# A change to a kernel

A Trainium2 kernel in raw Bass. Each change is traced through the code before it is run; then its result is given, and at the end why.

## The inputs

From the reference program:

~~~python
kernel_name = 'mk_cond_resid_d2_seqx_r2_319e91'
~~~

The reference program's inputs, by name, type and shape:

~~~text
x: float32 [8, 512, 2048]
itok_B_6_15: int32 [8]
itok_B_0_23: int32 [8]
L0_cond_base_weight: float32 [2048, 2048]
L0_cond_base_bias: float32 [2048]
L0_cond_lora_A_w: float32 [32, 16, 2048]
L0_cond_lora_B_w: float32 [32, 2048, 16]
L1_cond_W: float32 [2048, 2048]
L1_cond_b: float32 [2048]
L1_cond_lora_As: float32 [32, 2048, 16]
L1_cond_lora_Bs: float32 [32, 16, 2048]
~~~

## The kernel

This version passes the check below. Parts that the changes do not touch are left out, as marked.

~~~python
import concourse.bass as bass
from concourse import mybir
from contextlib import ExitStack
P = 128
PRODUCTS = (
    ("M5", ((0, 0), (0, 1)), +1, ((1, 1),), 0, (((0, 0), -1), ((0, 1), +1))),
    ("M3", ((0, 0),), 0, ((0, 1), (1, 1)), -1, (((0, 1), +1), ((1, 1), +1))),
    ("M2", ((1, 0), (1, 1)), +1, ((0, 0),), 0, (((1, 0), +1), ((1, 1), -1))),
    ("M4", ((1, 1),), 0, ((1, 0), (0, 0)), -1, (((0, 0), +1), ((1, 0), +1))),
    ("M1", ((0, 0), (1, 1)), +1, ((0, 0), (1, 1)), +1, (((0, 0), +1), ((1, 1), +1))),
    ("M7", ((0, 1), (1, 1)), -1, ((1, 0), (1, 1)), +1, (((0, 0), +1),)),
    ("M6", ((1, 0), (0, 0)), -1, ((0, 0), (0, 1)), +1, (((1, 1), +1),)),
)
NPROD = len(PRODUCTS)
M5, M3, M2, M4, M1, M7, M6 = range(NPROD)
UP = {M3: (1, 0, +1), M4: (0, 1, +1), M7: (0, 2, -1), M6: (1, 2, +1)}
# ... lines 17 to 19 left out
for late, early in ((M4, M3), (M6, M7)):
    for table in (UP_AFTER, B_SPLIT_AT, B_LOAD_AT):
        table[late] = table[early]
# ... lines 23 to 27 left out
def two_layer_lora_kernel(nc, x_t, ids0, ids1, w0_t, w1_t, bias0, bias1,
                          lora_a0, lora_a1, lora_b0, lora_b1, out_t):
    fp32, f32r, i32 = mybir.dt.float32, mybir.dt.float32r, mybir.dt.int32
# ... lines 31 to 33 left out
    BATCH, KT, _, T = x_t.shape
    MT = w0_t.shape[0]
    DIM = KT * P
    SLOTS, RANK, _ = lora_b0.shape
    MH = MT // 2
    KH = KT // 2
    KS = KH // 2
    SW = KS * P
    R2 = 2 * RANK
    QUADS = P // R2
    TT = T // P
    STEPS = MH * 2
    RAW = 4
    RAW2 = 3
    RING = 3
    XRING = 10
    XS = 3
    BANKS = 4
    B_PLACES = 4
    assert KT == MT and MH == 8 and KH == 8 and BATCH * RANK == P and R2 == 32 and TT == 4
    PRE = MT * P // (2 * T)
    NPL = PRE + BATCH // 2
# ... lines 56 to 58 left out
    PAIRS = [(2 * mp + mm, h) for mp in range(MH // 2) for h in range(2) for mm in range(2)]
    FOURS = [(4 * mq + mm, h) for mq in range(MH // 4) for h in range(2) for mm in range(4)]
    def order(q):
        return PAIRS if q == 0 else FOURS
    def freed(q, h):
        return max(j for j, (_, hh) in enumerate(order(q)) if hh == h)
# ... lines 65 to 70 left out
        pl, i = divmod(q, NPROD)
# ... lines 72 to 75 left out
    for i, pr in enumerate(PRODUCTS):
        for u, (blk, sign) in enumerate(pr[5]):
# ... lines 78 to 92 left out
        pl, i = divmod(q, NPROD)
        return ((pl - PRE) * len(UPS) + UPS.index(i)) * MH + m
    def b_units_at(g, table):
        out = []
        for q in (g // STEPS, g // STEPS + 1):
            if PRE * NPROD <= q < NQ and q % NPROD in UP:
                out += [(q, m) for m in range(MH) if q * STEPS + table[q % NPROD][m] == g]
# ... lines 100 to 113 left out
        pl, i = divmod(q, NPROD)
# ... lines 115 to 130 left out
    PARTS = [(pair, mg, at) for pair, ats in TURN_AT for mg, at in zip((0, 2, 1, 3), ats)]
    NPART = len(PARTS)
    PART_OF = {p[:2]: n for n, p in enumerate(PARTS)}
    PARTS_AT = {g: [n for n, p in enumerate(PARTS) if p[2] == g] for g in range(-1, STEPS)}
    PIN, PRAW = 4, 4
    PART_G_AT = [max(at + 2, 1) if n < NPART - 2 else at + 3 for n, (_, _, at) in enumerate(PARTS)]
    PART_ENDS = {max(n for n, p in enumerate(PARTS) if p[0] == pair): pair for pair, _, _ in PARTS}
# ... lines 138 to 149 left out
    with ctx:
# ... lines 151 to 156 left out
        def sem(name):
            return ctx.enter_context(nc.semaphore(name))
# ... lines 159 to 161 left out
        ag_t = nc.dram_tensor("ag_t", (BATCH, P, KT * RANK), fp32).ap()
        pb_t = nc.dram_tensor("pb_t", (3, BATCH, R2, DIM // 2), fp32).ap()
# ... lines 164 to 171 left out
        w_raw = sb("w_raw", [P, RAW, SW])
        w_second = sb("w_second", [P, RAW2, SW])
        w_hi = sb("w_hi", [P, RING, KS, P], f32r)
        w_lo = sb("w_lo", [P, RING, KS, P], f32r)
        a_split = sb("a_split", [P, KH, QUADS, R2], f32r)
        a_raw = sb("a_raw", [P, 2, KT, RANK])
        b_raw = sb("b_raw", [P, 2, P])
        b_split = sb("b_split", [P, 2, P], f32r)
        h_split = sb("h_split", [P, 2, T], f32r)
        q_half = sb("q_half", [P, T // 2])
# ... lines 182 to 184 left out
        h_bias = sb("h_bias", [P, BATCH])
        ids = sb("ids", [1, 2, BATCH], i32)
        def over(name, shape, dt, first, byte=0):
            return nc.alloc_sbuf_tensor_at(name, shape, dt, offset=home[first] + byte)
        K1 = 1024
        a_lo = over("a_lo", [P, KH, P], f32r, "a_raw")
        c_acc = over("c_acc", [P, 2, T], fp32, "h_split")
        b_half0 = over("b_half0", [P, KH * P], fp32, "a_raw")
        b_half1 = over("b_half1", [P, KH * P], fp32, "a_split")
        a1_raw = over("a1_raw", [P, BATCH, KT, RANK], fp32, "x_in", 16 * K1)
        b0_rows = over("b0_rows", [P, DIM], fp32, "c_out", 24 * K1)
        b0t_raw = over("b0t_raw", [P, KT, P], fp32, "c_out", 4 * K1)
        b0t_pair = over("b0t_pair", [P, 2, KT * (P + 2) + 32], f32r, "c_out", 12 * K1)
        b0t_lo, b0t_hi = (b0t_pair[:, i, 0:KT * (P + 2)].rearrange("p (k n) -> p k n", n=P + 2) for i in range(2))
        mask = over("mask", [P, P], fp32, "xop_hi", 18 * K1)
        e_bd = over("e_bd", [P, P], fp32, "xop_hi", 18 * K1 + 512)
        e_hi = over("e_hi", [P, P], f32r, "xop_hi", 19 * K1)
        e_lo = over("e_lo", [P, P], f32r, "xop_hi", 19 * K1 + 512)
        e_col = over("e_col", [P, 1], fp32, "q_half")
        b1_rows = over("b1_rows", [P, DIM], fp32, "x_in", 24 * K1)
        b1_hi = over("b1_hi", [P, DIM], f32r, "c_out", 4 * K1)
        b1_lo = over("b1_lo", [P, DIM], f32r, "x_in", 16 * K1)
        q_rows = over("q_rows", [P, DIM], fp32, "c_out", 24 * K1)
        qd_rows = over("qd_rows", [P, DIM // 2], fp32, "c_out", 12 * K1)
        b1d_rows = over("b1d_rows", [P, DIM // 2], fp32, "xop_lo", 16 * K1)
        a1_hi = over("a1_hi", [P, KT, BATCH, RANK], f32r, "x_in", 32 * K1)
        a1_lo = over("a1_lo", [P, KT, BATCH, RANK], f32r, "x_in", 40 * K1)
        w0_part = over("w0_part", [P, PIN, 4, 2 * P], fp32, "x_in")
        v_part = over("v_part", [P, PRAW, 2, SW], fp32, "c_out", 32 * K1)
        vp_hi = over("vp_hi", [P, 2, 2, SW], f32r, "c_out", 48 * K1)
        vp_lo = over("vp_lo", [P, 2, 2, SW], f32r, "c_out", 56 * K1)
        g_row = [over("g_row0", [P, T], fp32, "h_split"), over("g_row1", [P, T], fp32, "w_second", 4 * K1),
                 over("g_row2", [P, T], fp32, "w_second"), over("g_row3", [P, T], fp32, "w_second", 2 * K1)]
        ag = over("ag", [P, BATCH, KT, RANK], fp32, "c_out", 32 * K1)
        x_pre = over("x_pre", [P, 4, TT, KH, P], fp32, "x_in")
        c_pre = over("c_pre", [P, 4, TT, KH, P], fp32, "c_out")
# ... lines 221 to 226 stand in the diff
        t_bank = x_sum[0:2]
        part_bank = [acc[2], x_sum[2]]
        part_g = acc[3]
        ident_made = sem("ident_made")
        mask_made = sem("mask_made")
        h_bias_zero = sem("h_bias_zero")
        b0_loaded = sem("b0_loaded")
        b1_loaded = sem("b1_loaded")
        a1_loaded = sem("a1_loaded")
        t_filled = sem("t_filled")
        t_copied = sem("t_copied")
# ... lines 238 to 260 left out
        part_stored = [sem(f"part_stored{i}") for i in range(PRAW)]
        vp_hi_ready = sem("vp_hi_ready")
        vp_lo_ready = sem("vp_lo_ready")
        gp_done = sem("gp_done")
        gp_copied = sem("gp_copied")
# ... lines 266 to 271 stand in the diff
        w_summed = sem("w_summed")
        w_hi_ready = sem("w_hi_ready")
        w_lo_ready = sem("w_lo_ready")
        x_loaded = [sem(f"x_loaded{b}") for b in range(4)]
        u_diag_added = sem("u_diag_added")
# ... lines 277 to 284 left out
        a_pre_summed = sem("a_pre_summed")
# ... lines 286 to 305 left out
        def block_no(half, th):
            return half * 2 + th
        def as_tiles(ap):
            return ap.rearrange("p (o n) -> p o n", o=TT)
# ... lines 310 to 317 left out
        def x_tile(q, which, k):
            dh, th = PRODUCTS[q % NPROD][3][which]
            return x_of(q // NPROD, block_no(dh, th), k)
        def b_home(bu):
            n = bu % B_PLACES
# ... lines 323 to 332 stand in the diff
            return (pl * 2 + (1 - th) + 1) * TT
        def c_diag_count(blk, m):
            return ((0, 1), (0, 0), (1, 0), (1, 1)).index(blk) * TT + m % TT + 1
        U_DIAG_AT = {(0, M5, 10): (0, 1), (0, M3, 1): (0, 0), (0, M6, 3): (1, 1), (1, M2, 2): (1, 0)}
# ... lines 337 to 344 left out
        def slot_free_step(n):
            q, k = divmod(n, KH)
            return q * STEPS + freed(q, k // KS) + 1
# ... lines 348 to 353 left out
        def a_copies(v, which):
            half = a_half(v) if v % 2 else 1 - a_half(v)
            return (a_raw[:, which, half * KH:(half + 1) * KH, :].rearrange("p k (o r) -> p k o r", o=1)
                    .broadcast_to([P, KH, QUADS, RANK]))
# ... lines 358 to 373 left out
        def quarters_at(g, table):
            out = []
            for q in (g // STEPS - 1, g // STEPS):
                pl, i = divmod(q, NPROD)
                if 0 <= pl < PRE and i in table:
                    out += [(pl * 2 + 1 - DOWN[i][0], e) for e, at in enumerate(table[i]) if q * STEPS + at == g]
# ... lines 380 to 384 left out
        def q_home(u, e):
            at = q_place(u, e)
            return q_acc[:, at - 1, :] if at else q_half[:, :]
        def wait_all_stored(eng, units):
            for place in range(3):
                eng.wait_ge(p_stored[place], q_uses(place, units, 0) * 16)
# ... lines 391 to 395 left out
        def scale_at(g):
            q, j = divmod(g, STEPS)
            pl, i = divmod(q, NPROD)
            for n, (_, at, slots) in enumerate(C_ADD[pl] if pl < PRE else ()):
# ... lines 400 to 407 left out
        def _(sp):
            def load_part(n):
# ... lines 410 to 412 left out
                sp.dma_start(w0_part[:, n % PIN, :, :],
                             w0_t[mg * KS:(mg + 1) * KS, :, 2 * pair * P:(2 * pair + 2) * P].rearrange("m p n -> p m n")
                             ).then_inc(part_loaded[n % PIN], 16)
            def store_part(n):
                pair, mg, _ = PARTS[n]
                sp.wait_ge(part_copied, 2 * n + 2)
                sp.dma_start(v_t[2 * pair:2 * pair + 2, :, mg * SW:(mg + 1) * SW].rearrange("d p n -> p d n"),
                             v_part[:, n % PRAW, :, :]).then_inc(part_stored[n % PRAW], 16)
            def adapter_of(layer, b):
                return sp.value_load(ids[0:1, layer, b:b + 1], min_val=0, max_val=SLOTS - 1)
            def load_w(s):
# ... lines 424 to 438 left out
                oh, dh = PRODUCTS[i][1][0]
                col = (dh * KH + h * KS) * P
                sp.dma_start(w_raw[:, r, :], w_t[oh * MH + m, :, col:col + SW]).then_inc(wa_loaded[r], 16)
            def load_x(pl, half, th, k):
                b = block_no(half, th)
# ... lines 444 to 451 stand in the diff
            def load_a_pre(v):
                sp.wait_ge(down_done, v)
                if v == 1:
                    sp.wait_ge(b0t_stored, 16)
                half = a_half(v) if v % 2 else 0
                n = KH * P
                sp.dma_start(b_half0[:, :], b0t_t[:, half * n:(half + 1) * n]).then_inc(a_pre_loaded, 16)
                if v % 2 == 0:
                    sp.dma_start(b_half1[:, :], b0t_t[:, n:]).then_inc(a_pre_loaded, 16)
            def load_a(u):
# ... lines 462 to 468 left out
                sp.dma_start(a_raw[:, 0, :, :], lora_a0[bass.ds(adapter_of(0, b), 1), :, :]
                             .rearrange("o p (k r) -> (o p) k r", r=RANK)).then_inc(a_loaded, 16)
                sp.dma_start(a_raw[:, 1, :, :], ag_t[b, :, :].rearrange("p (k r) -> p k r", r=RANK)
                             ).then_inc(a_loaded, 16)
            def load_b(q, m):
                pl, i = divmod(q, NPROD)
                bu = b_unit(q, m)
                th, rows, _ = UP[i]
                if bu == 0:
# ... lines 478 to 480 left out
                    sp.wait_ge(b1_stored, BATCH * 16)
                if bu >= B_PLACES:
                    sp.wait_ge(b_lo_ready, bu - B_PLACES + 1)
                sp.dma_start(b_home(bu),
                             pb_t[rows, 2 * (pl - PRE) + th:2 * (pl - PRE) + th + 1, :, m * P:(m + 1) * P]
                             .broadcast_to([QUADS, R2, P])).then_inc(b_loaded[bu % B_PLACES], 16)
# ... lines 487 to 508 left out
            def store_p(u, e):
# ... lines 510 to 515 left out
                else:
                    dst = pb_t[2 if diff else pl, :, 0:RANK, col:col + T // 2]
                sp.dma_start(dst, q_home(u, e)).then_inc(p_stored[q_place(u, e)], 16)
            def store(q, m):
                pl, i = divmod(q, NPROD)
                for u, (blk, _) in enumerate(PRODUCTS[i][5]):
                    if FINAL[blk] == (i, u):
                        oh, th = blk
                        b = block_no(oh, th)
                        sp.wait_ge(c_updated, upd_count(q, m, u))
                        if pl < PRE:
                            if by_columns(pl, b) and m % 2 == 0:
                                continue
                            if oh == pl and m // TT == th:
                                sp.wait_ge(c_diag_done, c_diag_count(blk, m))
                            o, row = (2 * pl + th) * TT, (oh * MH + m) * P
                            if by_columns(pl, b):
                                src = c_pre[:, b, :, m - 1:m + 1, :].rearrange("p o m n -> p o (m n)")
                                row -= P
                            else:
                                src = as_tiles(c_out[:, b, m, :])
                            sp.dma_start(wc_t[o:o + TT, :, row:(oh * MH + m + 1) * P].rearrange("o p n -> p o n"), src
                                         ).then_inc(out_stored[b], 16)
# ... lines 539 to 557 stand in the diff
                sp.dma_start(bias[:, l, :], bias_d).then_inc(bias_loaded, 16)
            for n in PARTS_AT[-1]:
                store_part(n)
            for g in range(NG):
                q, j = divmod(g, STEPS)
                pl, i = divmod(q, NPROD)
                s = g + 6
                for n in PARTS_AT.get(g - 1, []) if g > 0 else []:
                    if n + PIN < NPART:
                        load_part(n + PIN)
# ... lines 568 to 578 stand in the diff
                if g == 5:
                    sp.wait_ge(t_copied, E_USE + 1)
                    sp.dma_start(hb_t.rearrange("(p o) -> p o", o=1), e_col[:, :]).then_inc(h_bias_stored, 16)
                if g == 7:
                    sp.wait_ge(t_filled, T_USES)
                    sp.wait_ge(b1d_ready, 1)
                if g in (7, 8):
                    for k in range(4 * (g - 7), 4 * (g - 7) + 4):
                        load_x(0, 0, 1, k)
                if g == 9:
# ... lines 589 to 591 left out
                    sp.dma_start(pb_t[2, :, RANK:R2, :], b1d_rows[:, :]).then_inc(small_stored, 16)
                if q == M1 and j < BATCH:
                    sp.dma_start(pb_t[0:2, j, RANK:R2, :].rearrange("h r n -> r h n"),
                                 lora_b1[bass.ds(adapter_of(1, j), 1), :, :].rearrange("o r (h n) -> (o r) h n", h=2)
                                 ).then_inc(b1_stored, 16)
                if g == 10:
                    sp.wait_ge(h_bias_stored, 16)
                    sp.wait_ge(h_bias_zero, 1)
                    for quad in (0, 2, 3):
                        sp.dma_start(h_bias[quad * R2 + RANK:(quad + 1) * R2, :],
                                     hb_t.rearrange("(b r) -> r b", r=RANK),
                                     allow_slow_non_contiguous=True).then_inc(h_bias_loaded, 16)
                if q == M3 and j < 2:
                    sp.wait_ge(part_filled, 2 * NPART)
                    for k in range(4 * j, 4 * j + 4):
                        load_x(0, 0, 0, k)
# ... lines 608 to 611 left out
                if q == M3 and j in X_BY_A1_LO + X_BY_A1_TWICE:
# ... lines 613 to 615 left out
                    load_x(0, 1, 0, k)
# ... lines 617 to 620 left out
                if pl + 1 < NPL and i == M7 and j >= 2 and (j % 2 == 0 or j == 15):
                    load_x(pl + 1, 1, 1, (j - 1) // 2)
                if pl + 1 < NPL and i == M6:
                    for n in range(2 * KH):
                        if j == 2 + n * 14 // 16:
                            load_x(pl + 1, 0, 1 - n // KH, n % KH)
                if pl > 0 and i == M3 and j == 0:
                    sp.wait_ge(c_scaled, min(pl, PRE) * 2 * KT)
                if pl > 0 and i == M3 and j % 2 == 0:
                    load_x(pl, 1, 0, j // 2)
# ... lines 631 to 651 left out
            for b in range(4):
                sp.wait_ge(out_stored[b], stores(b, NPL) * 16)
        @block.gpsimd
        def _(pool):
            nc.gpsimd.memset(ident[:, :], 1.0).then_inc(ident_made, 1)
# ... lines 657 to 662 stand in the diff
                                    base=0, channel_multiplier=1).then_inc(mask_made, 1)
# ... lines 664 to 669 stand in the diff
                if s >= RAW:
# ... lines 671 to 676 stand in the diff
                    part = slice(4 * n, 4 * n + 4)
                    nc.gpsimd.tensor_tensor(a1_twice[:, part, :, :], f(a1_hi[:, part, :, :]), f(a1_lo[:, part, :, :]),
                                            ALU.add).then_inc(a1_summed, 1)
                    pool.wait_ge(a1_summed, 2 * n + 1)
                    nc.gpsimd.tensor_tensor(a1_twice[:, part, :, :], a1_twice[:, part, :, :], a1_twice[:, part, :, :],
                                            ALU.add).then_inc(a1_summed, 1)
                for m in range(KH):
                    pool.wait_ge(c_updated, upd_count(M5, m, th))
                    pool.wait_ge(x_loaded[th], KH * 16)
                    pool.wait_ge(u_diag_added, u_diag_count(0, th))
                    nc.gpsimd.tensor_tensor(c_of(0, th, m), c_of(0, th, m), x_of(0, th, m),
                                            ALU.add).then_inc(resid_added, 1)
            for s in range(STEPS, NG):
                sign = PRODUCTS[s // STEPS % NPROD][2]
                if is_sum_w(s):
# ... lines 692 to 694 left out
                    nc.gpsimd.tensor_tensor(w_raw[:, r, :], w_raw[:, r, :], w_second[:, n % RAW2, :],
                                            ALU.add if sign > 0 else ALU.subtract).then_inc(w_summed, 1)
        @block.scalar
        def _(act_e):
            def copy_part(n, mm):
                act_e.wait_ge(part_filled, 2 * n + mm + 1)
                if n >= PRAW and mm == 0:
# ... lines 702 to 706 left out
                nc.scalar.activation(v_part[:, n % PRAW, mm, :], part_bank[mm][:, :], ACT.Copy).then_inc(part_copied, 1)
# ... lines 708 to 718 left out
            def w_split_hi(s):
                r = s % RAW
                if is_sum_w(s):
                    act_e.wait_ge(w_summed, SUM_STEPS[s + 1])
                else:
                    act_e.wait_ge(wa_loaded[r], wa_count(s))
                if s >= RING:
                    act_e.wait_ge(step_done, s - RING + 1)
                nc.scalar.activation(flat(w_hi[:, s % RING, :, :]), w_raw[:, r, :], ACT.Copy).then_inc(w_hi_ready, 1)
            def x_split_hi(q, k):
                n = q * KH + k
                if n >= XRING:
                    act_e.wait_ge(step_done, slot_free_step(n - XRING))
                if len(PRODUCTS[q % NPROD][3]) == 2:
                    ns = n_sums(q) + k
# ... lines 734 to 740 stand in the diff
                act_e.wait_ge(down_done, v)
                if v < PRE * 4:
                    if v % 2 == 0:
                        act_e.wait_ge(a_pre_summed, v // 2 + 1)
                    else:
# ... lines 746 to 753 left out
                for which in range(2):
                    nc.scalar.activation(a_split[:, :, :, which * RANK:(which + 1) * RANK], a_copies(v, which),
                                         ACT.Copy).then_inc(a_hi_ready, 1)
            def b_split_hi(q, m):
# ... lines 758 to 761 left out
                nc.scalar.activation(b_split[:, bu % 2, :], b_home(bu), ACT.Copy,
                                     scale=float(UP[q % NPROD][2])).then_inc(b_hi_ready, 1)
# ... lines 764 to 774 left out
            def load_second(s):
# ... lines 776 to 780 left out
                oh, dh = PRODUCTS[i][1][1]
# ... lines 782 to 787 left out
                        act_e.wait_ge(out_stored[b], stores(b, PRE if i == M2 else 1) * 16)
                if n >= RAW2:
                    act_e.wait_ge(w_summed, STEPS + n - RAW2 + 1)
                else:
                    act_e.wait_ge(g_turned, GROUPS)
# ... lines 793 to 819 stand in the diff
                if g + 2 < NG:
                    w_split_hi(g + 2)
                load_second(g + 2 + RAW2)
                for n in parts_split(g)[:1]:
                    split_part_hi(n)
# ... lines 825 to 829 left out
                for n in PARTS_AT.get(g, []) if g > 0 else []:
                    for mm in range(2):
                        copy_part(n, mm)
                if g == 2:
                    act_e.wait_ge(t_copied, 4)
                    act_e.wait_ge(bias_loaded, 32)
                    nc.scalar.activation(b0t_hi[:, :, 0:P], b0t_raw[:, :, :], ACT.Copy).then_inc(b0t_hi_ready, 1)
                    nc.scalar.activation(b0t_hi[:, :, P:], bias[:, 0, :].rearrange("p (k o) -> p k o", o=1)
                                         .broadcast_to([P, KT, 2]), ACT.Copy).then_inc(b0t_hi_ready, 1)
# ... lines 839 to 845 stand in the diff
                if g == 4:
                    act_e.wait_ge(e_masked, 1)
                    nc.scalar.activation(e_hi[:, :], e_bd[:, :], ACT.Copy).then_inc(e_hi_ready, 1)
                for b in b_units_at(g, B_SPLIT_AT):
                    b_split_hi(*b)
                for qq, k in x_tiles_at(g, X_HI_AT, X_SPLIT_FIRST):
                    x_split_hi(qq, k)
# ... lines 853 to 857 left out
        def _(dve):
# ... lines 859 to 869 left out
            def x_add(q, k):
                if len(PRODUCTS[q % NPROD][3]) == 2:
# ... lines 872 to 881 left out
                    nc.vector.tensor_tensor(shaped(q // NPROD, x_sum[x_bank(ns)][:, :]), x_tile(q, 0, k), x_tile(q, 1, k),
                                            ALU.add if sign > 0 else ALU.subtract).then_inc(x_summed, 1)
            def x_split_lo(q, k):
                n = q * KH + k
                dve.wait_ge(x_hi_ready, n + 1)
                if len(PRODUCTS[q % NPROD][3]) == 2:
                    src = shaped(q // NPROD, x_sum[x_bank(n_sums(q) + k)][:, :])
                else:
                    src = x_tile(q, 0, k)
                lo, hi = (shaped(q // NPROD, xop[:, n % XRING, :]) for xop in (xop_lo, xop_hi))
                nc.vector.tensor_tensor(lo, src, f(hi),
                                        ALU.subtract).then_inc(x_lo_ready, 1)
            def a_add(v):
                if v < PRE * 4:
                    if v % 2 == 0:
                        dve.wait_ge(a_pre_loaded, a_pre_count(v))
                        nc.vector.tensor_tensor(b_half0[:, :], b_half0[:, :], b_half1[:, :], ALU.add
# ... lines 899 to 901 left out
                if w % 2 == 0:
                    other = (1 - a_half(v)) * KH
                    dve.wait_ge(a_loaded, (w // 2 + 1) * 32)
                    nc.vector.tensor_tensor(a_raw[:, :, other:other + KH, :], a_raw[:, :, 0:KH, :], a_raw[:, :, KH:KT, :],
                                            ALU.add).then_inc(a_summed, 1)
            def a_split_lo(v):
# ... lines 908 to 912 left out
                half = a_half(v) if v % 2 else 1 - a_half(v)
                nc.vector.tensor_tensor(a_split[:, :, 1, :].rearrange("p k (t r) -> p t k r", t=2),
                                        a_raw[:, :, half * KH:(half + 1) * KH, :],
                                        f(a_split[:, :, 0, :]).rearrange("p k (t r) -> p t k r", t=2),
                                        ALU.subtract).then_inc(a_lo_ready, 1)
            def b_split_lo(q, m):
                bu = b_unit(q, m)
                rows = slice(3 * R2, P)
                dve.wait_ge(b_hi_ready, bu + 1)
                nc.vector.scalar_tensor_tensor(b_split[rows, bu % 2, :], b_home(bu)[rows, :],
                                               float(UP[q % NPROD][2]), f(b_split[rows, bu % 2, :]),
                                               ALU.mult, ALU.subtract).then_inc(b_lo_ready, 1)
            def h_split_lo(pl, th):
                u = h_unit(pl, th) - PRE * 2
                b = 2 * (pl - PRE) + th
                rows = slice(2 * R2, 3 * R2)
                dve.wait_ge(h_hi_ready, u + 1)
                nc.vector.scalar_tensor_tensor(h_split[rows, th, :], h_acc[rows, :], h_bias[rows, b:b + 1],
                                               f(h_split[rows, th, :]), ALU.add, ALU.subtract
                                               ).then_inc(h_lo_ready, 1)
            def p_add(u, e):
# ... lines 934 to 941 left out
                else:
                    nc.vector.tensor_tensor(quarter, part, quarter, ALU.add).then_inc(p_added, 1)
            def scale_c(n):
                pl, r = divmod(n, 2 * KT)
                second, first = r // KT, r % KT == 0
                (half, th), _, _ = C_ADD[pl][r // KH]
                k = r % KH
                tile = half * KH + k
# ... lines 950 to 954 left out
                    if second:
                        for place in (1, 2):
                            dve.wait_ge(p_stored[place], (pl + 1) * 16)
                    nc.vector.memset(c_acc[:, th, :], 0.0).then_inc(c_zeroed, 1)
                    dve.wait_ge(c_zeroed, pl * 2 + second + 1)
# ... lines 960 to 966 stand in the diff
                nc.vector.scalar_tensor_tensor(acc_t, x_of(pl, block_no(half, th), k),
                                               bias[:, 0, tile:tile + 1], acc_t,
                                               ALU.mult, ALU.add).then_inc(c_scaled, 1)
            def c_reduce(n):
                pl, second = divmod(n, 2)
                tile = (2 * pl + 1 - second) * TT
                dve.wait_ge(c_turned, n + 1)
                nc.vector.tensor_reduce(c_bias[:, tile:tile + TT], as_tiles(h_acc[:, :]), AXIS.X, ALU.add
                                        ).then_inc(c_reduced, 1)
                dve.wait_ge(c_reduced, n + 1)
                nc.vector.tensor_tensor(c_bias[:, tile:tile + TT], c_bias[:, tile:tile + TT],
                                        bias[:, 1, tile:tile + TT], ALU.add).then_inc(c_biased, 1)
            def add_u_diagonal(pl, th):
# ... lines 980 to 986 stand in the diff
                if i in UP and pl >= PRE:
                    dve.wait_ge(up_done, b_unit(q, m) + 1)
                else:
                    dve.wait_ge(step_done, q * STEPS + finished(q, m) + 1)
# ... lines 991 to 1001 left out
                for u, (blk, sign) in enumerate(PRODUCTS[i][5]):
                    oh, th = blk
                    b = block_no(oh, th)
                    c = c_of(pl, b, m)
                    turn = TOUCHES[blk].index((i, u, sign))
                    if turn == 0 and pl > 0:
                        dve.wait_ge(out_stored[b], stores(b, pl) * 16)
                    if q == M5:
                        nc.vector.tensor_scalar(c, bank, float(sign), None, ALU.mult).then_inc(c_updated, 1)
# ... lines 1011 to 1017 stand in the diff
                        old = c
                        i_old, u_old, _ = TOUCHES[blk][turn - 1]
                        dve.wait_ge(c_updated, upd_count(pl * NPROD + i_old, m, u_old))
                        if (q, blk) == (M3, (0, 1)):
# ... lines 1022 to 1024 left out
                    if pl >= PRE and BIAS_AT[blk] == (i, u):
                        col = oh * MH + m
                        nc.vector.scalar_tensor_tensor(c, bank, c_bias[:, col:col + 1], old,
                                                       ALU.add, ALU.add).then_inc(c_updated, 1)
                    elif sign > 0:
                        nc.vector.tensor_tensor(c, bank, old, ALU.add).then_inc(c_updated, 1)
                    else:
                        nc.vector.tensor_tensor(c, old, bank, ALU.subtract).then_inc(c_updated, 1)
                    if pl < PRE and FINAL[blk] == (i, u) and oh == pl and m // TT == th:
# ... lines 1034 to 1049 stand in the diff
            for k in range(KS, KH):
                x_split_lo(0, k)
            for g in range(NG + 4):
                q, j = divmod(g, STEPS)
                pl, i = divmod(q, NPROD)
# ... lines 1055 to 1066 left out
                if g == 2:
                    dve.wait_ge(t_copied, 4)
                    nc.vector.tensor_tensor(b_half0[:, :], flat(b0t_raw[:, 0:KH, :]), flat(b0t_raw[:, KH:KT, :]),
                                            ALU.add).then_inc(a_pre_summed, 1)
                if g == 3:
                    dve.wait_ge(b0t_hi_ready, 2)
                    dve.wait_ge(bias_loaded, 32)
                    nc.vector.tensor_tensor(b0t_lo[:, :, P:], bias[:, 0, :].rearrange("p (k o) -> p k o", o=1)
                                            .broadcast_to([P, KT, 2]), f(b0t_hi[:, :, P:]),
# ... lines 1076 to 1078 left out
                if g == 4:
                    a_split_lo(0)
                    dve.wait_ge(b1_hi_ready, 1)
                    nc.vector.tensor_tensor(b1_lo[:, :], b1_rows[:, :], f(b1_hi[:, :]),
# ... lines 1083 to 1088 left out
                    nc.vector.tensor_scalar(e_col[:, :], bank[:, P:P + 1], 2.0, None, ALU.mult).then_inc(e_added, 1)
                    dve.wait_ge(e_added, 2)
                    nc.vector.tensor_tensor(e_bd[:, :], bank[:, hi:hi + P], e_bd[:, :], ALU.add).then_inc(e_added, 1)
                    nc.vector.scalar_tensor_tensor(e_col[:, :], bank[:, hi + P:hi + P + 1], 2.0, e_col[:, :],
                                                   ALU.mult, ALU.add).then_inc(t_copied, 1)
                    dve.wait_ge(e_added, 3)
                    nc.vector.tensor_tensor(e_bd[:, :], e_bd[:, :], mask[:, :], ALU.mult).then_inc(e_masked, 1)
                if g == 5:
# ... lines 1097 to 1099 left out
                    nc.vector.tensor_tensor(b1d_rows[:, :], b1_rows[:, DIM // 2:], b1_rows[:, 0:DIM // 2],
# ... lines 1101 to 1109 left out
                if q == M3 and j in AG_AT:
# ... lines 1111 to 1116 left out
                    nc.vector.tensor_tensor(
                        ag[:, :, 4 * n:4 * n + 4, :], a1_twice[:, 4 * n:4 * n + 4, :, :].rearrange("p i b r -> p b i r"),
                        x_sum[n % XS][:, :].rearrange("p (i b r) -> p b i r", i=4, b=BATCH),
                        ALU.add).then_inc(ag_added, 1)
# ... lines 1121 to 1127 left out
                for qq, k in x_tiles_at(g, X_LO_AT, X_SPLIT_FIRST):
                    if k >= 2:
                        x_split_lo(qq, k)
                for qq, k in x_tiles_at(g, X_SUM_AT, X_SUM_FIRST):
                    x_add(qq, k)
                for qq, k in x_tiles_at(g, X_LO_AT, X_SPLIT_FIRST):
                    if k < 2:
                        x_split_lo(qq, k)
# ... lines 1136 to 1147 left out
        def _(pe):
            def turn(n, tiles):
# ... lines 1150 to 1152 left out
                for i, tile in enumerate(tiles):
# ... lines 1154 to 1157 left out
            def make_e():
# ... lines 1159 to 1163 left out
                for kt in range(KT):
                    nc.tensor.matmul(bank[:, 0:2 * n].rearrange("p (d n) -> p d n", d=2), cat(a1_hi, kt),
                                     b0t_pair[:, :, kt * n:(kt + 1) * n], start=(kt == 0), stop=False)
                    mm = nc.tensor.matmul(bank[:, n:2 * n], cat(a1_lo, kt), b0t_hi[:, kt, :],
                                          start=False, stop=(kt == KT - 1))
                mm.then_inc(t_filled, 1)
# ... lines 1170 to 1179 left out
            def turn_part(n, mm):
                bank = part_bank[mm]
                if mm == 0:
                    pe.wait_ge(part_loaded[n % PIN], (n // PIN + 1) * 16)
                if n > 0:
                    pe.wait_ge(part_copied, 2 * (n - 1) + mm + 1)
                for ml in range(KS):
                    last = nc.tensor.transpose(bank[:, ml * P:(ml + 1) * P],
                                               w0_part[:, n % PIN, ml, mm * P:(mm + 1) * P], ident[:, :])
                last.then_inc(part_filled, 1)
            def add_part_g(n):
# ... lines 1191 to 1196 left out
                first = n == min(m for m, p in enumerate(PARTS) if p[0] == pair)
                for ml in range(KS):
                    mt = mg * KS + ml
# ... lines 1200 to 1203 left out
                    mm = nc.tensor.matmul(out, cat(a1_hi, mt), vl, start=False, stop=(n in PART_ENDS and ml == KS - 1))
                mm.then_inc(gp_done, 1)
# ... lines 1206 to 1219 left out
            def down(q, ks):
# ... lines 1221 to 1224 left out
                for k in ks:
# ... lines 1226 to 1236 left out
                    if k == KS:
# ... lines 1238 to 1244 left out
                    mm = nc.tensor.matmul(h_acc[:, :], cols, xop_lo[:, n % XRING, :], start=False, stop=end)
                    if k == KH - 1:
                        mm.then_inc(down_done, 1)
# ... lines 1248 to 1255 left out
            def turn_c(n):
# ... lines 1257 to 1261 left out
                for i in range(TT):
                    last = nc.tensor.transpose(h_acc[:, i * P:(i + 1) * P],
                                               c_acc[:, 1 - second, i * P:(i + 1) * P], ident[:, :])
                last.then_inc(c_turned, 1)
            def keep_clock(n):
# ... lines 1267 to 1273 stand in the diff
            keep_clock(16)
# ... lines 1275 to 1281 stand in the diff
                    s = q * STEPS + j
                    bank = bank_of(q, m)
                    products = [n for n in range(NPART) if PART_G_AT[n] == s]
# ... lines 1285 to 1293 stand in the diff
                    pe.wait_ge(w_hi_ready, s + 1)
                    if h == 0:
                        if q == 0 and m < 2:
                            pass
                        elif q == 0:
# ... lines 1299 to 1304 left out
                            pe.wait_ge(gp_copied, len(PART_ENDS))
                        else:
                            qq, mm_ = divmod(q * MH + m - BANKS, MH)
                            pe.wait_ge(c_updated, evicted(qq, mm_))
# ... lines 1309 to 1315 stand in the diff
                    for k, place, kk in tiles:
                        turn_before(kk)
                        if first_use:
                            pe.wait_ge(x_hi_ready, q * KH + k + 1)
                        nc.tensor.matmul(bank[:, :], w_hi[:, s % RING, kk, :], xop_hi[:, place, :],
                                         start=(k == 0), stop=False)
                    for k, place, kk in tiles:
                        turn_before(KS + kk)
# ... lines 1324 to 1328 left out
                    for k, place, kk in tiles:
                        turn_before(2 * KS + kk)
                        mm = nc.tensor.matmul(bank[:, :], w_lo[:, s % RING, kk, :], xop_hi[:, place, :],
                                              start=False, stop=end and kk == KS - 1)
                    mm.then_inc(step_done, 1)
# ... lines 1334 to 1339 stand in the diff
                        turn_b0_rows(1)
                    if s == E_AFTER:
                        make_e()
                    if s in Q_AFTER:
                        for n in range(2):
# ... lines 1345 to 1348 left out
                    if i in DOWN and j in down_at:
                        down(q, range(0, KS) if j == down_at[0] else range(KS, KH))
# ... lines 1351 to 1356 left out
def kernel(x, itok_B_6_15, itok_B_0_23, L0_cond_base_weight, L0_cond_base_bias, L0_cond_lora_A_w,
# ... lines 1358 to 1369 left out
    arrays = {
        "x_t": np.asarray(x).reshape(batch, tokens, tiles, P).transpose(0, 2, 3, 1),
        "ids0": np.asarray(itok_B_6_15),
        "ids1": np.asarray(itok_B_0_23),
        "w0_t": w_tiles(L0_cond_base_weight),
        "w1_t": w_tiles(L1_cond_W),
# ... lines 1376 to 1379 left out
        "lora_a1": np.asarray(L1_cond_lora_As).reshape(slots, tiles, P, rank).transpose(0, 2, 1, 3)
                     .reshape(slots, P, tiles * rank),
        "lora_b0": np.asarray(L0_cond_lora_B_w).transpose(0, 2, 1),
        "lora_b1": np.asarray(L1_cond_lora_Bs),
# ... lines 1384 to 1393 left out
~~~

## The check

Each version is built for the chip and then run in the instruction-level simulator with its race detector on. The run must end, and the outputs must be finite and agree with the reference within bounds. A version can fail by a data race, a semaphore race, a deadlock, NaN or inf, wrong values, a read of memory that it has not written, or a refusal by the build. The simulator fills memory that was never written with NaN and refuses most reads of bytes that still belong to an earlier tile. The race detector takes semaphore waits and drains, with what follows from them, as order. Queue order serves between TensorE's matmuls and transposes, except in the row-tile case below; on another engine it does not order a compute instruction's write after an earlier compute instruction's read, whatever the distance. It also counts as data races, when nothing orders them, two engines on one PSUM bank and 32-partition quadrant, reads included; two matmuls from different row tiles of one tiling mode into one bank and quadrant; and two Pool instructions in which different Q7 cores both read or both write the same 16 partitions, the cores being counted from each operand's start partition. A wait on an engine's compute instruction covers its earlier compute instructions. Most reads of SBUF or PSUM bytes last written under another tensor's name are refused, padding included.

## Change 1, to the kernel above

~~~diff
--- before.py
+++ after.py
@@ -221,6 +221,9 @@
         q_acc = over("q_acc", [P, 2, T // 2], fp32, "h_split")
         a1_twice = over("a1_twice", [P, KT, BATCH, RANK], fp32, "x_in", 32 * K1)
         b_more = over("b_more", [P, 2, P], fp32, "q_half")
+        ids_rows = over("ids_rows", [P, 2], i32, "q_half", 512)
+        lane = over("lane", [P, 2], i32, "q_half", 544)
+        gather = over("gather", [P, 2], i32, "q_half", 576)
         acc = [pb(f"acc{i}") for i in range(BANKS)]
         x_sum = [pb(f"x_sum{i}") for i in range(XS)]
         h_acc = pb("h_acc")
@@ -266,6 +269,10 @@
         g_turned = sem("g_turned")
         resid_added = sem("resid_added")
         ids_loaded = sem("ids_loaded")
+        ids_rows_loaded = sem("ids_rows_loaded")
+        lane_made = sem("lane_made")
+        gather_made = sem("gather_made")
+        x_first = [sem(f"x_first{i}") for i in range(2)]
         bias_loaded = sem("bias_loaded")
         wa_loaded = [sem(f"wa_loaded{i}") for i in range(RAW)]
         wb_loaded = [sem(f"wb_loaded{i}") for i in range(RAW2)]
@@ -323,10 +330,16 @@
             return b_raw[:, n, :] if n < 2 else b_more[:, n - 2, :]
         def stores(b, pl):
             return sum(MH // 2 if by_columns(p, b) else MH for p in range(pl))
+        def wait_block(eng, pl, b):
+            if (pl, b) == (0, 3):
+                for half in range(2):
+                    eng.wait_ge(x_first[half], 16 * KS)
+            else:
+                eng.wait_ge(x_loaded[b], (pl + (b != 3)) * 16 * KH)
         def wait_x(eng, q, which):
             dh, th = PRODUCTS[q % NPROD][3][which]
             pl = q // NPROD
-            eng.wait_ge(x_loaded[block_no(dh, th)], (pl + 1) * 16 * KH)
+            wait_block(eng, pl, block_no(dh, th))
             if pl < PRE and dh == pl:
                 eng.wait_ge(u_diag_added, u_diag_count(pl, th))
         def u_diag_count(pl, th):
@@ -444,8 +457,9 @@
                 if pl < PRE:
                     o, kh = divmod(k, 2)
                     row = (half * KH + kh * KS) * P
+                    landed = x_first[kh] if (pl, b) == (0, 3) else x_loaded[b]
                     sp.dma_start(flat(x_pre[:, b, o, kh * KS:(kh + 1) * KS, :]),
-                                 w1_t[(2 * pl + th) * TT + o, :, row:row + SW]).then_inc(x_loaded[b], 16)
+                                 w1_t[(2 * pl + th) * TT + o, :, row:row + SW]).then_inc(landed, 16)
                 else:
                     sp.dma_start(x_in[:, b, k, :], x_t[2 * (pl - PRE) + th, half * KH + k, :, :]
                                  ).then_inc(x_loaded[b], 16)
@@ -539,19 +553,20 @@
                         else:
                             sp.dma_start(out_t[2 * (pl - PRE) + th, oh * MH + m, :, :], c_out[:, b, m, :]
                                          ).then_inc(out_stored[b], 16)
-            for l, ids_d in enumerate((ids0, ids1)):
-                sp.dma_start(ids[0:1, l, :], ids_d.rearrange("(o n) -> o n", o=1)).then_inc(ids_loaded, 16)
+            def load_a1(b):
+                sp.dma_start(a1_raw[:, b, :, :], lora_a1[bass.ds(adapter_of(1, b), 1), :, :]
+                             .rearrange("o p (k r) -> (o p) k r", r=RANK)).then_inc(a1_loaded, 16)
             for n in range(2):
                 load_part(n)
-            for k in range(KH):
-                load_x(0, 1, 1, k)
+            for o in range(TT):
+                load_x(0, 1, 1, 2 * o)
+            sp.wait_ge(ids_loaded, 32)
+            for b in range(BATCH // 2, BATCH):
+                load_a1(b)
             for n in range(2, PIN):
                 load_part(n)
-            sp.wait_ge(ids_loaded, 32)
-            for b in range(BATCH):
-                sp.dma_start(b0_rows[b * RANK:(b + 1) * RANK, :],
-                             lora_b0[bass.ds(adapter_of(0, b), 1), :, :].rearrange("o r n -> (o r) n")
-                             ).then_inc(b0_loaded, 16)
+            for o in range(TT):
+                load_x(0, 1, 1, 2 * o + 1)
             for n in PARTS_AT[-1]:
                 load_part(n + PIN)
             for l, bias_d in enumerate((bias0, bias1)):
@@ -568,11 +583,6 @@
                     store_part(n)
                 if STEPS <= s < NG:
                     load_w(s)
-                if g < 2:
-                    for b in range(4 * g, 4 * g + 4):
-                        sp.dma_start(b1_rows[b * RANK:(b + 1) * RANK, :],
-                                     lora_b1[bass.ds(adapter_of(1, b), 1), :, :].rearrange("o r n -> (o r) n")
-                                     ).then_inc(b1_loaded, 16)
                 if g == 2:
                     sp.wait_ge(t_copied, 4)
                     sp.dma_start(b0t_t[:, :], flat(b0t_raw[:, :, :])).then_inc(b0t_stored, 16)
@@ -657,6 +667,7 @@
             pool.wait_ge(ident_made, 1)
             nc.gpsimd.affine_select(ident[:, :], ident[:, :], [[-1, P]], ALU.is_equal, 0.0,
                                     base=0, channel_multiplier=1).then_inc(ident_made, 1)
+            nc.gpsimd.iota(lane[:, :], [[0, 2]], base=0, channel_multiplier=1).then_inc(lane_made, 1)
             nc.gpsimd.memset(mask[:, :], 2.0).then_inc(mask_made, 1)
             pool.wait_ge(mask_made, 1)
             nc.gpsimd.affine_select(mask[:, :], mask[:, :], [[-RANK, BATCH], [0, RANK]], ALU.is_ge, 0.0,
@@ -664,6 +675,11 @@
             pool.wait_ge(mask_made, 2)
             nc.gpsimd.affine_select(mask[:, :], mask[:, :], [[RANK, BATCH], [0, RANK]], ALU.is_ge, 0.0,
                                     base=RANK - 1, channel_multiplier=-1).then_inc(mask_made, 1)
+            def gather_rows(layer, rows, table, landed):
+                pool.wait_ge(gather_made, 1)
+                nc.gpsimd.indirect_dma_start(rows[:, :], None, table.rearrange("s r n -> (s r) n"),
+                                             bass.IndirectOffsetOnAxis(ap=gather[:, layer:layer + 1], axis=0)
+                                             ).then_inc(landed, 16)
             for s in range(STEPS):
                 (n0, n1), mm = sum_parts(s), s % 2
                 pool.wait_ge(part_copied, 2 * n1 + mm + 1)
@@ -671,6 +687,10 @@
                     pool.wait_ge(w_lo_ready, s - RAW + 1)
                 nc.gpsimd.tensor_tensor(w_raw[:, s % RAW, :], v_part[:, n0 % PRAW, mm, :],
                                         v_part[:, n1 % PRAW, mm, :], ALU.add).then_inc(w_summed, 1)
+                if s == 1:
+                    gather_rows(0, b0_rows, lora_b0, b0_loaded)
+                if s == 3:
+                    gather_rows(1, b1_rows, lora_b1, b1_loaded)
             for th in (1, 0):
                 for n in range(GROUPS) if th == 0 else ():
                     pool.wait_ge(gp_done, NPART)
@@ -734,7 +754,10 @@
                     act_e.wait_ge(x_summed, ns + 1)
                     src = shaped(q // NPROD, x_sum[x_bank(ns)][:, :])
                 else:
-                    wait_x(act_e, q, 0)
+                    if q == 0:
+                        act_e.wait_ge(x_first[k // KS], 16 * KS)
+                    else:
+                        wait_x(act_e, q, 0)
                     src = x_tile(q, 0, k)
                 nc.scalar.activation(shaped(q // NPROD, xop_hi[:, n % XRING, :]), src, ACT.Copy).then_inc(x_hi_ready, 1)
             def a_split_hi(v):
@@ -793,27 +816,33 @@
                 col = (dh * KH + h * KS) * P
                 act_e.dma_start(w_second[:, n % RAW2, :], w_source(pl)[oh * MH + m, :, col:col + SW]
                                 ).then_inc(wb_loaded[n % RAW2], 16)
+            for l, ids_d in enumerate((ids0, ids1)):
+                act_e.dma_start(ids[0:1, l, :], ids_d.rearrange("(o n) -> o n", o=1)).then_inc(ids_loaded, 16)
+            for l, ids_d in enumerate((ids0, ids1)):
+                act_e.dma_start(ids_rows[:, l:l + 1], ids_d.rearrange("(b o) -> b o", o=1)
+                                .broadcast_to([BATCH, RANK])).then_inc(ids_rows_loaded, 16)
             act_e.wait_ge(ident_made, 2)
             nc.scalar.activation(h_bias[:, :], ident[:, 0:BATCH], ACT.Copy, scale=0.0).then_inc(h_bias_zero, 1)
             act_e.wait_ge(ids_loaded, 32)
-            for b in range(BATCH):
+            for b in range(BATCH // 2):
                 slot = act_e.value_load(ids[0:1, 1, b:b + 1], min_val=0, max_val=SLOTS - 1)
                 act_e.dma_start(a1_raw[:, b, :, :], lora_a1[bass.ds(slot, 1), :, :]
                                 .rearrange("o p (k r) -> (o p) k r", r=RANK)).then_inc(a1_loaded, 16)
-            for s in range(2):
-                w_split_hi(s)
+            x_split_hi(0, 0)
+            w_split_hi(0)
+            for k in range(1, KS):
+                x_split_hi(0, k)
+            w_split_hi(1)
             for n in PARTS_AT[-1]:
                 split_part_hi(n)
-            for k in range(KS):
-                x_split_hi(0, k)
             act_e.wait_ge(a1_loaded, BATCH * 16)
             nc.scalar.activation(a1_hi[:, :, :, :], a1_raw[:, :, :, :].rearrange("p b k r -> p k b r"),
                                  ACT.Copy).then_inc(a1_hi_ready, 1)
-            for n, ks in zip(PARTS_AT[0], ((4, 5), (6, 7))):
+            for k in range(KS, KH):
+                x_split_hi(0, k)
+            for n in PARTS_AT[0]:
                 for mm in range(2):
                     copy_part(n, mm)
-                for k in ks:
-                    x_split_hi(0, k)
             for g in range(NG):
                 q, j = divmod(g, STEPS)
                 pl, i = divmod(q, NPROD)
@@ -839,7 +868,7 @@
                 if g == 3:
                     act_e.wait_ge(a_pre_summed, 1)
                     a_split_hi(0)
-                    act_e.wait_ge(b1_loaded, BATCH * 16)
+                    act_e.wait_ge(b1_loaded, 16)
                     act_e.wait_ge(b0t_stored, 16)
                     act_e.wait_ge(b0t_lo_ready, 2)
                     nc.scalar.activation(b1_hi[:, :], b1_rows[:, :], ACT.Copy).then_inc(b1_hi_ready, 1)
@@ -960,7 +989,7 @@
                 else:
                     dve.wait_ge(c_scaled, n)
                 if k == 0:
-                    dve.wait_ge(x_loaded[block_no(half, th)], (pl + 1) * 16 * KH)
+                    wait_block(dve, pl, block_no(half, th))
                     if half == pl:
                         dve.wait_ge(u_diag_added, u_diag_count(pl, th))
                 acc_t = as_tiles(c_acc[:, th, :])
@@ -980,7 +1009,7 @@
                 for t in range(TT):
                     tile = x_pre[:, block_no(pl, th), t, th * TT + t, :]
                     if t == 0:
-                        dve.wait_ge(x_loaded[block_no(pl, th)], (pl + 1) * 16 * KH)
+                        wait_block(dve, pl, block_no(pl, th))
                     nc.vector.tensor_tensor(tile, tile, ident[:, :], ALU.add).then_inc(u_diag_added, 1)
             def evict(q, m):
                 pl, i = divmod(q, NPROD)
@@ -1011,7 +1040,7 @@
                         continue
                     if turn == 0:
                         old = x_of(pl, b, m)
-                        dve.wait_ge(x_loaded[b], (pl + 1) * KH * 16)
+                        wait_block(dve, pl, b)
                         if oh == pl:
                             dve.wait_ge(u_diag_added, u_diag_count(pl, th))
                     else:
@@ -1034,16 +1063,22 @@
                         tile = c_pre[:, b, m % TT, m, :] if by_columns(pl, b) else c_out[:, b, m, m % TT * P:(m % TT + 1) * P]
                         dve.wait_ge(c_updated, upd_count(q, m, u))
                         nc.vector.tensor_tensor(tile, tile, ident[:, :], ALU.subtract).then_inc(c_diag_done, 1)
+            dve.wait_ge(lane_made, 1)
+            nc.vector.tensor_single_scalar(lane[:, :], lane[:, :], RANK - 1, ALU.bitwise_and).then_inc(lane_made, 1)
+            dve.wait_ge(lane_made, 2)
+            dve.wait_ge(ids_rows_loaded, 32)
+            nc.vector.scalar_tensor_tensor(gather[:, :], ids_rows[:, :], float(RANK), lane[:, :], ALU.mult, ALU.add
+                                           ).then_inc(gather_made, 1)
             for n in PARTS_AT[-1]:
                 for mm in range(2):
                     dve.wait_ge(part_filled, 2 * n + mm + 1)
                     nc.vector.tensor_copy(v_part[:, n, mm, :], part_bank[mm][:, :]).then_inc(part_copied, 1)
+            for k in range(KS):
+                x_split_lo(0, k)
             for s in range(2):
                 w_split_lo(s)
             for n in PARTS_AT[-1]:
                 split_part_lo(n)
-            for k in range(KS):
-                x_split_lo(0, k)
             dve.wait_ge(a1_hi_ready, 1)
             nc.vector.tensor_tensor(a1_lo[:, :, :, :], a1_raw[:, :, :, :].rearrange("p b k r -> p k b r"),
                                     f(a1_hi[:, :, :, :]), ALU.subtract).then_inc(a1_lo_ready, 1)
@@ -1267,7 +1302,7 @@
                 for _ in range(n):
                     nc.tensor.transpose(h_acc[:, 0:P], ident[:, :], ident[:, :])
             def turn_b0_rows(g):
-                pe.wait_ge(b0_loaded, BATCH * 16)
+                pe.wait_ge(b0_loaded, 16)
                 for n in range(2 * g, 2 * g + 2):
                     turn(n, [b0_rows[:, (4 * n + i) * P:(4 * n + i + 1) * P] for i in range(4)])
             pe.wait_ge(ident_made, 2)
@@ -1275,7 +1310,7 @@
             for n in PARTS_AT[-1]:
                 for mm in range(2):
                     turn_part(n, mm)
-            keep_clock(72)
+            keep_clock(20)
             for q in range(NQ):
                 pl, i = divmod(q, NPROD)
                 for j, (m, h) in enumerate(order(q)):
@@ -1285,9 +1320,9 @@
                     turns = [(n, mm) for n in PARTS_AT.get(s, []) for mm in range(2)]
                     behind = []
                     if s == 0:
-                        turns = turns[:2]
+                        turns = []
                     elif s == 1:
-                        turns, behind = [(PARTS_AT[0][1], mm) for mm in range(2)], turns
+                        turns, behind = [], turns
                     if s != 1:
                         for n in products:
                             add_part_g(n)
@@ -1309,7 +1344,7 @@
                     first_use = j in (order(q).index((0, 0)), order(q).index((0, 1)))
                     end = h == 1 and (i not in UP or pl < PRE)
                     tiles = [(h * KS + kk, (q * KH + h * KS + kk) % XRING, kk) for kk in range(KS)]
-                    turn_at = {0: (), 2: (0, 6) if s > 1 else (10, 11), 4: (0, 3, 6, 9)}[len(turns)]
+                    turn_at = {0: (), 2: (0, 6), 4: (0, 3, 6, 9)}[len(turns)]
                     def turn_before(n):
                         if n in turn_at:
                             turn_part(*turns[turn_at.index(n)])
@@ -1334,6 +1369,9 @@
                     if s == 1:
                         for n in products:
                             add_part_g(n)
+                        for n in PARTS_AT[0]:
+                            for mm_ in range(2):
+                                turn_part(n, mm_)
                         turn_b0_rows(0)
                         for n, mm_ in behind:
                             turn_part(n, mm_)
~~~

### Trace

1. The diff in order.
   - `ids_rows`, `lane`, `gather`: three [P,2] i32 views on `q_half` at bytes 512, 544 and 576.
   - Five new semaphores, `x_first` being a pair.
   - `wait_block` replaces waits on `x_loaded`. Plane 0, block 3 now counts on `x_first[kh]`.
   - SP: the id loads move to ACT, `a1_raw` rows 4 to 7 move to SP, and the x loads split into even and odd k. The per-adapter loads of `b0_rows` and `b1_rows` go.
   - Pool: an `iota`, and two indirect gathers after s = 1 and s = 3.
   - ACT: id loads, four `a1_raw` loads, and x and w splits in a new order. x tiles 4 to 7 now precede the copies of `PARTS_AT[0]`.
   - `b1_loaded` and `b0_loaded` are awaited at 16.
   - DVE: mask and multiply-add for `gather`, and `x_split_lo` before `w_split_lo`.
   - PE: `keep_clock(20)`. `PARTS_AT[0]` is turned after step 1.

2. The views. `q_half` is [P, T//2] fp32. T = TT·P = 512, so it has 1024 bytes. The views end at 584, inside it. `e_col` has bytes 0 to 3, and the views are 32 bytes apart, so padding to 32 would not overlap. `b_more` and `q_half` themselves cover these bytes later. The last reader of `gather` is the b1 gather. ACT waits `b1_loaded` 16 before `b1_hi`, and DVE waits `b1_hi_ready` at g = 4. Any later DVE write of `q_half` is ordered after that read. DVE's own reads of `ids_rows` and `lane` precede `gather_made`, which Pool awaits before that gather. The write-after-read chain therefore runs through semaphores.

3. The x counts. `load_x(0,1,1,k)` has `o, kh = divmod(k, 2)`. Even k = 0, 2, 4, 6 gives o = 0..3 with kh = 0: four DMAs, so `x_first[0]` reaches 64 = 16·KS. Odd k gives `x_first[1]` 64. M5 reads (1,1), block 3. `x_split_hi(0,k)` waits `x_first[k // KS]`, which covers columns kh·KS to kh·KS+3 of every o, tile k among them. Each wait is for the full total, so DMAs sharing a semaphore do no harm.

4. Later x counts. `x_loaded[3]` gets nothing in plane 0. Plane 1 ends at 128, and `wait_block(1,3)` asks (1 + 0)·128 = 128. Block 0 in plane 0 asks 128, as loaded. Pool waits `x_loaded[th]` for blocks 0 and 1 only, so it is untouched. The printed waits in `wait_x`, the c-scale, the u-diagonal and `evict` all use the new helper. Lines left out may hold others and are not judged.

5. The id loads. ACT sends `ids`, then `ids_rows[:, l:l+1]` from an [8,1] view broadcast to [8,16]. Destination order p = 16b + r matches source b, r, with 128 elements each. Is the shape difference legal? `load_b` sends [QUADS,R2,P] into a [P,P] home, so unequal shapes of equal count are accepted. The source's last dim has step 0 and count 16. The h_bias load, whose last step is 16, carries `allow_slow_non_contiguous=True`, and this one does not. The Trainium skill (DMA: Bandwidth & Descriptors) says a source may repeat, and a strided last dim is only slow, one descriptor per element. Whether the builder's check objects to step 0 is not visible, so a risk of refusal remains.

6. Index arithmetic. `iota` with step 0 and channel multiplier 1 writes p in both columns, then `lane_made` 1. DVE ands with 15, giving p mod 16, and waits `lane_made` 2. Its own increment comes only after it saw 1, so neither wait can be met by the other's increment. `ids_rows_loaded` 32 is two DMAs of 16. Then gather = id·16 + p mod 16. The VectorE page says integers are converted to fp32 and are exact below 2^24, and these are small. Both SBUF inputs start at partition 0, one quadrant. The row of table (s r) n is id·RANK + r, which is what row b·16 + r of `b0_rows` held before.

7. The gathers. Pool waits `gather_made` 1. One indirect DMA adds 16, matching `b0_loaded` and `b1_loaded` at 16. SWDGE is the right path for indirect DMA. `b0_rows` sits at c_out 24 to 32 KiB. `b0t_pair` reaches into it (12 KiB plus 16896 bytes), but ACT writes `b0t_hi` only after `t_copied` 4, so the turns have read the rows. `b1_rows` is x_in 24 to 32 KiB, beside `a1_raw` at 16 to 24 and `a1_hi` from 32. `x_pre` block 1 covers it, and its loads at g = 7 and 8 stand behind `b1d_ready`. Moving the first write to Pool meets no earlier user.

8. `a1_raw`. ACT loads rows 0 to 3 and SP rows 4 to 7, for 8·16 = 128 in all. ACT waits `BATCH * 16`. SP waits `ids_loaded` 32 before `value_load`. Its source is now ACT's queue, issued before ACT's first wait, so ACT cannot hold up this wait of SP.

9. Deadlock over the start, followed in order.
   - PE turns parts 0 and 1. DVE copies them (`part_copied` 4) after `gather_made`, which needs only Pool's iota and ACT's DMAs.
   - Pool adds s = 0 and 1, which need counts up to 4, and issues the b0 gather.
   - ACT: x 0, w 0, x 1 to 3, w 1. DVE then makes x_lo 0 to 3 and w_lo 0 and 1. x_lo needs x_hi 4, and w_hi 0 needs `w_summed`, which Pool has.
   - PE runs steps 0 and 1, both h = 0, needing x tiles 0 to 3 only.
   - ACT waits a1 and x 4 to 7. Their loads precede every SP wait on `part_filled` for the n + PIN loads, given that `load_part` for n < PIN has none; its head is left out.
   - PE turns part 2 (waits 3 and 4) and part 3 (waits 5 and 6). ACT's copy of part 2 supplies these.

10. After step 1. `turn_b0_rows(0)` waits `b0_loaded`, given by Pool before its s = 2. Of the `behind` parts, part 4 waits 7 and 8, from ACT's copy of part 3, and part 5 waits 9 and 10, from ACT's copy of part 4 at g = 1. ACT enters g = 0 with `w_split_hi(2)`, needing the sum of parts 2 and 3, already copied. Pool's b1 gather follows s = 3, which needs count 8, and ACT needs it only at g = 3. No cycle appears.

11. Increment order of `part_copied`. Could ACT's fifth come before DVE's fourth? ACT passed `w_split_hi(1)`, behind `w_summed` of s = 1, behind `part_copied` 4. The order is fixed.

12. PSUM. Parts use `acc[2]` and `x_sum[2]`. Steps 0 and 1 are m = 0 and 1, and `acc[2]` serves m = 2 only from s = 18. `t_bank` is `x_sum[0:2]`, apart. PE's later turn gives no new pair, and each copy waits on `part_filled`. `turn_at` is indexed with 0, 2 or 4, and empty turns hit (). `keep_clock` writes `h_acc` only.

13. Weighing. No race, cycle or miscount was found in the printed lines. The riskiest new access is the gather's read of `gather`, closed by `pool.wait_ge(gather_made, 1)` before it and by the `b1_loaded` to `b1_hi_ready` chain after it. The remaining doubt is a build refusal, through the step-0 last dim or the bitwise immediate. The forecast is a pass.

Verdict before the run: it passes the check (chance of passing: 72 in 100).

### Result

The version passed the check. It also gave the right result on a Trainium2 chip.

## Why change 1 passed

A near version failed with a data race:

~~~text
RaceCondition: Single-core race (core 0)
WRITE(b_half0_51) without proper synchronization with prior op READ(gather_86) that updates b1_loaded to 16, but this WRITE only waited on b1_loaded >= 0.
Prior Instruction I-2833 :  PL DMACopy out=[dt.float32@b1_rows_62_set:[[2048, 128], [1, 2048]]] in=[dt.float32@lora_b1_set:[[2048, 512], [1, 2048]], dt.int32@gather_86_set+1:[[2, 128], [1, 1]], R[Pool_last_index_2831]] queue=qPoolDynamic mode=Copy oob_is_err=True cce_op=AluOpType.bypass single_packet=False ant_dge_precooked=False  update:S[b1_loaded]+=16
[cut]
~~~

From that version to this one:

~~~diff
--- before.py
+++ after.py
@@ -222,7 +222,7 @@
         a1_twice = over("a1_twice", [P, KT, BATCH, RANK], fp32, "x_in", 32 * K1)
         b_more = over("b_more", [P, 2, P], fp32, "q_half")
-        ids_rows = over("ids_rows", [P, 2], i32, "b_raw")
-        lane = over("lane", [P, 2], i32, "b_raw", 32)
-        gather = over("gather", [P, 2], i32, "b_raw", 64)
+        ids_rows = over("ids_rows", [P, 2], i32, "q_half", 512)
+        lane = over("lane", [P, 2], i32, "q_half", 544)
+        gather = over("gather", [P, 2], i32, "q_half", 576)
         acc = [pb(f"acc{i}") for i in range(BANKS)]
         x_sum = [pb(f"x_sum{i}") for i in range(XS)]
~~~

The fragile point is where the three small views live. `gather` must stay intact until the second indirect DMA, issued after Pool's `s == 3`, has read it.

In the near version the views lay on `b_raw`. `b_half0` is `[P, KH * P]` fp32, 4096 bytes, placed at `a_raw`, which holds only 2048 bytes. It therefore runs on over the next buffers, and the message confirms that it meets `gather`. At `g == 2` DVE writes `b_half0` after `dve.wait_ge(t_copied, 4)`. That wait implies the b0 gather is done, since the turns read `b0_rows`, but says nothing about the b1 gather. Hence "only waited on b1_loaded >= 0". The writer is cut from the message, so this add is the likely one.

Here `over("gather", [P, 2], i32, "q_half", 576)` ends at byte 584 of 1024, away from `b_half0`. `e_col` takes only bytes 0 to 3. ACT's `act_e.wait_ge(b1_loaded, 16)` precedes `b1_hi_ready`, which DVE awaits at `g == 4`, so DVE writes to `q_half` after that wait follow the read.

The deciding rule comes from the message: a compute instruction's write needs a wait or an explicit drain that implies completion of the DMA that read those bytes.

The trace in hindsight. Step 2 decided it: the views sit within the 1024 bytes of `q_half`, and the `b1_loaded` to `b1_hi_ready` chain orders later DVE writes after the gather's read. It did not ask which other tenants reach past their named buffer, the risk that the near version shows. Steps 9 to 11 rested on left-out lines for which parts each Pool sum takes, and step 12 on the left-out `bank_of`. Step 2 also took for granted that `q_half` is first overwritten after g = 4. The result settles the doubts of steps 5 and 13: the build accepts the step-0 broadcast source and the bitwise immediate, and the chip run gave the right result.

To carry over. When small index tiles for an indirect DMA are laid over a reused buffer, add up in bytes every view that can reach those bytes, including views placed at an earlier buffer and longer than it. Then check that each next writer waits on something that implies the DMA's completion.
